# Expert phase: per-tile slots for gates and row ids, earlier release of the input tile, and reordered weight cuts at expert boundaries

A Trainium2 kernel in raw Bass, reviewed for correctness before it was run.

## The reference

~~~python
import numpy as np
import jax
import jax.numpy as jnp
def _softmax(x, axis=-1):
    return jax.nn.softmax(x, axis=axis)
def _gelu(x):
    return jax.nn.gelu(x, approximate=True)
def _silu(x):
    return jax.nn.silu(x)
def _sigmoid(x):
    return jax.nn.sigmoid(x)
def _layernorm(x, axis=-1, eps=1e-05):
    m = jnp.mean(x, axis=axis, keepdims=True)
    v = jnp.var(x, axis=axis, keepdims=True)
    return (x - m) / jnp.sqrt(v + eps)
def _scatter_add(tgt, idx, src, axis=0):
    return tgt.at[idx].add(src)
def _segment_sum(src, seg, n):
    return jax.ops.segment_sum(src, seg, n)
kernel_name = 'mk_pixart_resid_d1_seqx_r4_12a65c'
def setup_inputs(seed: int=0):
    np.random.seed(seed)
    _w = jnp.asarray
    def _rec_inputs():
        import jax
        import jax.numpy as jnp
        _rk = jax.random.key(seed)
        x = -0.0002928 + 1 * jax.random.normal(jax.random.fold_in(_rk, 1), (16, 256, 512), jnp.float32)
        _lenS = 256 - jax.random.randint(jax.random.fold_in(_rk, 7), (16,), 0, max(1, 256 // 4) + 1, jnp.int32)
        _lenS2 = 256 - jax.random.randint(jax.random.fold_in(_rk, 8), (16,), 0, max(1, 256 // 4) + 1, jnp.int32)
        _ctx_2048P = jax.random.normal(jax.random.fold_in(_rk, 11), (16, 16, 512), jnp.float32)
        _ctx_2048c = jax.random.dirichlet(jax.random.fold_in(_rk, 511), 0.3 * jnp.ones((16,), jnp.float32), (16, 256))
        _ctx_2048t = jnp.einsum('bsk,bkd->bsd', _ctx_2048c, _ctx_2048P)
        _ctx_2048t = _ctx_2048t * jax.lax.rsqrt(jnp.mean(jnp.square(_ctx_2048t)) + 1e-12) * 0.953939
        ctx_2048 = -1.39393e-06 + 0.999914 * (_ctx_2048t + 0.3 * jax.random.normal(jax.random.fold_in(_rk, 611), (16, 256, 512), jnp.float32))
        itok_B_779_1933 = jax.random.randint(jax.random.fold_in(_rk, 12), (16,), 779, 1934, jnp.int32)
        return (x, ctx_2048, itok_B_779_1933)
    x, ctx_2048, itok_B_779_1933 = _rec_inputs()
    def _L0_xcond_setup():
        import jax, jax.numpy as jnp
        import numpy as np
        NUM_HEADS = 8
        HEAD_DIM = 64
        AVG_K_LENGTH = 20
        SCALE = 1.0 / (HEAD_DIM ** 0.5 * float(np.log(AVG_K_LENGTH)))
        key = jax.random.key(seed)
        k1, k2, k3, k4 = jax.random.split(key, 4)
        B, HD, LQ, LK = (4, NUM_HEADS * HEAD_DIM, 512, 512)
        q = jax.random.normal(k1, (B, HD, LQ), dtype=jnp.float32)
        k = jax.random.normal(k2, (B, HD, LK), dtype=jnp.float32)
        v = jax.random.normal(k3, (B, HD, LK), dtype=jnp.float32)
        k_length = jax.random.randint(k4, (B,), 128, LK + 1, dtype=jnp.int32)
        return {'q': q, 'k': k, 'v': v, 'k_length': k_length}
    _L0_xcond_all = _L0_xcond_setup()
    _L0_xcond_in = {k: v for k, v in _L0_xcond_all.items() if k in ()}
    del _L0_xcond_all
    def _L0_ffn_setup():
        import jax, jax.numpy as jnp
        import numpy as np
        import math
        D_MODEL = 512
        D_FF = 2048
        NUM_EXPERTS = 8
        TOP_K = 2
        CAPACITY_FACTOR = 1.25
        BATCH, SEQ = (4, 512)
        def _moe_forward(x, Wg, w1, w2):
            B, T, d = x.shape
            S = B * T
            E, K = (NUM_EXPERTS, TOP_K)
            C = math.ceil(CAPACITY_FACTOR * S * K / E)
            xr = x.reshape(S, d)
            probs = jax.nn.softmax(xr @ Wg, axis=-1)
            gate_vals, expert_idx = jax.lax.top_k(probs, K)
            flat_e = expert_idx.reshape(-1)
            oh = jax.nn.one_hot(flat_e, E, dtype=jnp.int32)
            pos = jnp.sum((jnp.cumsum(oh, axis=0) - 1) * oh, axis=1)
            kept = pos < C
            i = jnp.arange(S * K)
            slot = i % K * S + i // K
            sentinel = S * K
            pos_w = jnp.where(kept, pos, C)
            dispatch_mask = jnp.full((E, C), sentinel, dtype=jnp.int32)
            dispatch_mask = dispatch_mask.at[flat_e, pos_w].set(slot.astype(jnp.int32), mode='drop')
            combine_weights = (gate_vals * kept.reshape(S, K)).T
            dispatched = xr[dispatch_mask.reshape(-1) % S].reshape(E, C, d)
            h = jax.nn.relu(jnp.einsum('ecd,edf->ecf', dispatched, w1))
            expert_out = jnp.einsum('ecf,efd->ecd', h, w2)
            rerouted = jnp.zeros((S * K + 1, d), dtype=expert_out.dtype)
            rerouted = rerouted.at[dispatch_mask.reshape(-1)].set(expert_out.reshape(-1, d))
            rerouted = rerouted[:-1].reshape(K, S, d)
            out = jnp.einsum('ks,ksm->sm', combine_weights, rerouted)
            return out.reshape(B, T, d)
        key = jax.random.key(seed)
        k1, k2, k3, k4 = jax.random.split(key, 4)
        x = jax.random.normal(k1, (BATCH, SEQ, D_MODEL), dtype=jnp.float32)
        Wg = jax.random.normal(k2, (D_MODEL, NUM_EXPERTS), dtype=jnp.float32) * 0.02
        w1 = jax.random.normal(k3, (NUM_EXPERTS, D_MODEL, D_FF), dtype=jnp.float32) * 0.02
        w2 = jax.random.normal(k4, (NUM_EXPERTS, D_FF, D_MODEL), dtype=jnp.float32) * 0.02
        return {'x': x, 'Wg': Wg, 'w1': w1, 'w2': w2}
    _L0_ffn_all = _L0_ffn_setup()
    _L0_ffn_in = {k: v for k, v in _L0_ffn_all.items() if k in ('Wg', 'w1', 'w2')}
    del _L0_ffn_all
    return {'x': x, 'ctx_2048': ctx_2048, 'itok_B_779_1933': itok_B_779_1933, 'L0_ffn_Wg': _L0_ffn_in['Wg'], 'L0_ffn_w1': _L0_ffn_in['w1'], 'L0_ffn_w2': _L0_ffn_in['w2']}
def reference(x, ctx_2048, itok_B_779_1933, L0_ffn_Wg, L0_ffn_w1, L0_ffn_w2):
    import jax
    import jax.numpy as jnp
    def _L0_xcond_ref(q, k, v, k_length):
        import jax, jax.numpy as jnp
        import numpy as np
        NUM_HEADS = 8
        HEAD_DIM = 64
        AVG_K_LENGTH = 20
        SCALE = 1.0 / (HEAD_DIM ** 0.5 * float(np.log(AVG_K_LENGTH)))
        b, hd, lq = q.shape
        lk = k.shape[-1]
        d = hd // NUM_HEADS
        qh = q.reshape(b, NUM_HEADS, d, lq)
        kh = k.reshape(b, NUM_HEADS, d, lk)
        vh = v.reshape(b, NUM_HEADS, d, lk)
        s = SCALE * jnp.log(k_length.astype(jnp.float32))[:, None, None, None]
        attn = jnp.einsum('bhdq,bhdk->bhqk', qh, kh)
        attn = jax.nn.softmax(s * attn, axis=-1)
        out = jnp.einsum('bhqk,bhdk->bhdq', attn, vh)
        return out.reshape(b, hd, lq)
    def _L0_ffn_ref(x, Wg, w1, w2):
        import jax, jax.numpy as jnp
        import numpy as np
        import math
        D_MODEL = 512
        D_FF = 2048
        NUM_EXPERTS = 8
        TOP_K = 2
        CAPACITY_FACTOR = 1.25
        BATCH, SEQ = (4, 512)
        def _moe_forward(x, Wg, w1, w2):
            B, T, d = x.shape
            S = B * T
            E, K = (NUM_EXPERTS, TOP_K)
            C = math.ceil(CAPACITY_FACTOR * S * K / E)
            xr = x.reshape(S, d)
            probs = jax.nn.softmax(xr @ Wg, axis=-1)
            gate_vals, expert_idx = jax.lax.top_k(probs, K)
            flat_e = expert_idx.reshape(-1)
            oh = jax.nn.one_hot(flat_e, E, dtype=jnp.int32)
            pos = jnp.sum((jnp.cumsum(oh, axis=0) - 1) * oh, axis=1)
            kept = pos < C
            i = jnp.arange(S * K)
            slot = i % K * S + i // K
            sentinel = S * K
            pos_w = jnp.where(kept, pos, C)
            dispatch_mask = jnp.full((E, C), sentinel, dtype=jnp.int32)
            dispatch_mask = dispatch_mask.at[flat_e, pos_w].set(slot.astype(jnp.int32), mode='drop')
            combine_weights = (gate_vals * kept.reshape(S, K)).T
            dispatched = xr[dispatch_mask.reshape(-1) % S].reshape(E, C, d)
            h = jax.nn.relu(jnp.einsum('ecd,edf->ecf', dispatched, w1))
            expert_out = jnp.einsum('ecf,efd->ecd', h, w2)
            rerouted = jnp.zeros((S * K + 1, d), dtype=expert_out.dtype)
            rerouted = rerouted.at[dispatch_mask.reshape(-1)].set(expert_out.reshape(-1, d))
            rerouted = rerouted[:-1].reshape(K, S, d)
            out = jnp.einsum('ks,ksm->sm', combine_weights, rerouted)
            return out.reshape(B, T, d)
        return _moe_forward(x, Wg, w1, w2)
    x = x + _L0_xcond_ref(_layernorm(x, axis=-1), ctx_2048, ctx_2048, itok_B_779_1933)
    x = x + _L0_ffn_ref(_layernorm(x, axis=-1), L0_ffn_Wg, L0_ffn_w1, L0_ffn_w2)
    return x
_drawn_inputs = setup_inputs
def setup_inputs(seed=0):
    import zlib
    import numpy as np
    out = dict(_drawn_inputs(seed))
    spreads = {}
    factors = {}
    for name, (base, spread) in spreads.items():
        noise = np.random.default_rng([zlib.crc32(name.encode()), seed]).standard_normal(out[name].shape)
        drawn = base * np.exp(spread * noise) if base else spread * noise
        out[name] = jnp.asarray(drawn.astype(out[name].dtype))
    for name, factor in factors.items():
        out[name] = (out[name] * factor).astype(out[name].dtype)
    return out
~~~

## The kernel before

This version passed the check below.

Parts that the change does not touch are left out, as marked.

~~~python
from contextlib import ExitStack
import concourse.bass as bass
import numpy as np
from concourse import mybir
F32 = mybir.dt.float32
F32R = mybir.dt.float32r
I32 = mybir.dt.int32
U32 = mybir.dt.uint32
ALU = mybir.AluOpType
ACT = mybir.ActivationFunctionType
AX = mybir.AxisListType.X
P = 128
B, CH, D = 16, 256, 512
HEADS = 8
HD = CH // HEADS
HPG = P // HD
G = B * CH // P
S = B * CH
NC4 = D // P
E, TOPK, FF = 8, 2, 2048
CAP = -(-5 * S * TOPK // (4 * E))
T = 256
TILES = CAP // T
NF = FF // P
ROW = 528
GATE0, IDCOL = D, D + E
EPS = 1e-5
SCALE = 1.0 / (64 ** 0.5 * float(np.log(20)))
U = 8
STACK = 3 * HD
MROWS = 2 * HPG
PIECES = 16
NRAW = 4
PREP, LOADX = -2, -3
ST, PV, OUT, LN = 2, 3, 4, 5
class Slot:
# ... lines 37 to 47 left out
    def ring(self, lag, ring):
        return (self.k - lag) % ring
    def wait(self, eng, sem, lag, each=1, minus=0, ahead=False):
        if not isinstance(self.it, int):
            eng.wait_ge(sem, self.it * (U * each) + ((self.k - lag + 1) * each - minus))
# ... lines 53 to 64 left out
def layer(nc, x, ctx, klen, wg, w1, w2, out, disp):
# ... lines 66 to 68 left out
    with nc.sbuf_tensor("totals", [P, E], I32) as totals:
        attention_and_dispatch(nc, x_rows, ctx_rows, klen, wg, out_rows, disp, totals)
        experts(nc, w1, w2, out_rows, disp, totals)
def attention_and_dispatch(nc, x_rows, ctx_rows, klen, wg, out_rows, disp, totals):
    with ExitStack() as stack:
        def sb(name, shape, dt=F32):
            return stack.enter_context(nc.sbuf_tensor(name, shape, dt))
        def sem(name):
            return stack.enter_context(nc.semaphore(name))
# ... lines 78 to 137 left out
        ps_s = [stack.enter_context(nc.psum_tensor(f"ps_s{i}", [P, D], F32)) for i in range(2)]
        ps_t = [stack.enter_context(nc.psum_tensor(f"ps_t{i}", [P, D], F32)) for i in range(2)]
        ps_o = stack.enter_context(nc.psum_tensor("ps_o", [P, D], F32))
        ps_l = stack.enter_context(nc.psum_tensor("ps_l", [P, D], F32))
        ps_a = stack.enter_context(nc.psum_tensor("ps_a", [P, D], F32))
        ps_b = stack.enter_context(nc.psum_tensor("ps_b", [P, D], F32))
# ... lines 144 to 216 left out
        @block.gpsimd
        def _(pool):
            nc.gpsimd.memset(ident[:], 0.0).then_inc(zeroed, 1)
            nc.gpsimd.memset(ones[:], 1.0).then_inc(zeroed, 1)
            nc.gpsimd.memset(nhalf[:], -0.5).then_inc(pool_const, 1)
            nc.gpsimd.memset(zeros[:], 0).then_inc(zeros_ready, 1)
            pool.wait_ge(zeros_ready, 1)
            nc.gpsimd.iota(tok_i[:], [[P, G]], base=0, channel_multiplier=1).then_inc(pool_const, 1)
            nc.gpsimd.iota(e_i[:], [[1, E]], base=0, channel_multiplier=0).then_inc(pool_const, 1)
            pool.wait_ge(zeroed, 2)
            nc.gpsimd.affine_select(out=ident[:], in_=ident[:], compare_op=ALU.not_equal, fill=1.0, base=0,
                                    pattern=[[-1, P]], channel_multiplier=1).then_inc(pool_const, 1)
            nc.gpsimd.affine_select(out=earlier[:], in_=ones[:], compare_op=ALU.is_gt, fill=0.0, base=0,
                                    pattern=[[1, P]], channel_multiplier=-1).then_inc(pool_const, 1)
            pool.wait_ge(pool_const, 5)
            pool.wait_ge(dve_const, 1)
            for part in range(2):
                if part:
                    pool.wait_ge(zeroed, 3)
                nc.gpsimd.affine_select(out=sel[STACK:P], in_=sel[STACK:P], compare_op=ALU.not_equal, fill=1.0,
                                        base=-HPG * part, pattern=[[-1, HPG], [0, D]],
                                        channel_multiplier=1).then_inc(zeroed, 1)
            for s in slots(pool):
                if s.has(PREP):
                    i = s.ring(PREP, 2)
                    s.wait(pool, veps1, PREP)
                    nc.gpsimd.tensor_tensor(st1[i][:, 9:10], st1[i][:, 8:9], nhalf[:], ALU.pow).then_inc(rstd1, 1)
                    if s.has(PREP + 2):
                        pool.wait_ge(stack_ld[s.ring(PREP + 2, 4)], s.rounds(PREP + 2, 4) * (16 * 24))
                    s.wait(pool, khi_ready, PREP)
                    nc.gpsimd.tensor_tensor(klo[i][:], ct[s.ring(PREP, 4)][:], khi[i][:].bitcast(F32),
                                            ALU.subtract).then_inc(klo_ready, 1)
                    s.wait(pool, qhi_ready, PREP)
                    nc.gpsimd.tensor_tensor(qlo[i][:], qf[:], qhi[i][:].bitcast(F32),
                                            ALU.subtract).then_inc(qlo_ready, 1)
                i9 = s.ring(9, 4) // 2
                b9 = s.it * (U // 2) + ((s.k - 9) // 2 + 1)
                if s.k % 2 and s.has(9):
                    pool.wait_ge(rt["rowd"], b9)
                    pool.wait_ge(rt["gate"], b9)
                    nc.gpsimd.tensor_tensor(rowi[i9][:], rowd[i9][:], zeros[:], ALU.add
                                            ).then_inc(rt["rowi"], 1)
                    pool.wait_ge(rt["rowi"], b9)
                if s.has(OUT):
                    s.wait(pool, veps2, OUT)
                    i = s.ring(OUT, 2)
                    nc.gpsimd.tensor_tensor(st2[i][:, 9:10], st2[i][:, 8:9], nhalf[:], ALU.pow).then_inc(rstd2, 1)
                if s.k % 2 and s.has(9):
                    pool.wait_ge(fill_st, 16 * E)
                    for half in range(2):
                        for k in range(TOPK):
                            r = s.ring(9 - half, 8)
                            nc.gpsimd.indirect_dma_start(
                                out=disp[:, :], in_=xrow[r][:], in_offset=None,
                                out_offset=bass.IndirectOffsetOnAxis(
                                    ap=rowi[i9][:, TOPK * half + k:TOPK * half + k + 1].bitcast(U32), axis=0),
                                bounds_check=E * CAP - 1, oob_is_err=False).then_inc(row_st[r], 16)
                    for half in range(2):
                        pool.wait_ge(row_st[s.ring(9 - half, 8)], s.rounds(9 - half, 8) * (16 * TOPK))
        @block.scalar
        def _(act):
# ... lines 278 to 321 left out
        def _(dve):
# ... lines 323 to 329 left out
            dve.wait_ge(dve_const, 2)
            nc.vector.memset(fill[:, IDCOL:IDCOL + 1].bitcast(I32), S).then_inc(dve_const, 1)
            dve.wait_ge(const_ld, 32)
            nc.vector.tensor_copy(klen_f[:], klen_i[:]).then_inc(dve_const, 1)
# ... lines 334 to 336 left out
            dve.wait_ge(dve_const, 5)
            nc.vector.tensor_scalar(e_row0[:], e_f[:], float(CAP), None, ALU.mult).then_inc(dve_const, 1)
            dve.wait_ge(sharp_ln, 1)
            nc.vector.tensor_scalar(sharp[:], sharp[:], SCALE, None, ALU.mult).then_inc(dve_const, 1)
            dve.wait_ge(zeroed, 4)
            for i in range(4):
                nc.vector.tensor_copy(kst[i][STACK:P], sel[STACK:P]).then_inc(sel_ready, 1)
            dve.wait_ge(dve_const, 7)
            def bcast(ap, shape):
                return ap.unsqueeze(len(shape) - 1).to_broadcast(shape)
            for s in slots(dve):
                def batch(lag):
                    return s.it * (U // 2) + ((s.k - lag) // 2 + 1)
                for j in range(HPG):
# ... lines 351 to 358 left out
                    if s.has(0):
                        for c in range(NC4):
# ... lines 361 to 363 left out
                            nc.vector.tensor_reduce(nmax[s.ring(0, 2)][:, c, j:j + 1], ps_s[c % 2][:], AX, ALU.max,
                                                    negate=True).then_inc(max_done, 1)
                    if j == 0 and s.has(OUT):
                        s.wait(dve, lt_done, OUT)
# ... lines 368 to 380 left out
                    if j == 1 and s.has(PREP):
                        i, t = s.ring(PREP, 2), xt[s.ring(PREP, 8)]
                        nc.vector.bn_aggr(st1[i][:, 6:8], st1[i][:, 0:6]).then_inc(var1, 1)
                        s.wait(dve, var1, PREP)
                        nc.vector.tensor_scalar(st1[i][:, 8:9], st1[i][:, 7:8], EPS, None, ALU.add).then_inc(veps1, 1)
                        s.wait(dve, rstd1, PREP)
                        b = s.it * (U // 2) + (s.k - PREP) // 2
                        nc.vector.tensor_tensor(st1[i][:, 10:11], st1[i][:, 9:10], sharp[:, bass.ds(b, 1)],
                                                ALU.mult).then_inc(rs1, 1)
                        s.wait(dve, rs1, PREP)
                        s.wait(dve, qlo_ready, PREP + 1)
                        nc.vector.tensor_scalar(qf[:], t[:], st1[i][:, 6:7], st1[i][:, 10:11],
                                                ALU.subtract, ALU.mult).then_inc(q_ready, 1)
                    if j == 2 and s.has(OUT):
                        i = s.ring(OUT, 2)
                        s.wait(dve, r_done, OUT)
                        s.wait(dve, o_saved, OUT)
                        nc.vector.tensor_tensor(o_sb[:], ps_a[:], o_sb[:], ALU.mult).then_inc(scaled, 1)
                        s.wait(dve, scaled, OUT)
                        if s.has(OUT + 2):
                            dve.wait_ge(x1_st[i], s.rounds(OUT + 2, 2) * 16)
                        nc.vector.tensor_tensor(x1[i][:], o_sb[:], xt[s.ring(OUT, 8)][:], ALU.add).then_inc(x1_ready, 1)
                        s.wait(dve, x1_ready, OUT)
                        nc.vector.bn_stats(st2[i][:, 0:6], x1[i][:]).then_inc(stat2, 1)
                    if j == 3 and s.has(OUT):
                        i = s.ring(OUT, 2)
                        nc.vector.bn_aggr(st2[i][:, 6:8], st2[i][:, 0:6]).then_inc(var2, 1)
                        s.wait(dve, var2, OUT)
                        nc.vector.tensor_scalar(st2[i][:, 8:9], st2[i][:, 7:8], EPS, None, ALU.add).then_inc(veps2, 1)
                    if j == 3 and s.has(0):
                        i = s.ring(0, 2)
# ... lines 412 to 417 left out
                    if j == 3 and s.has(OUT):
# ... lines 419 to 422 left out
                        nc.vector.tensor_scalar(xrow[r][:, 0:D], x1[i][:], st2[i][:, 6:7], st2[i][:, 9:10],
                                                ALU.subtract, ALU.mult).then_inc(x2_ready, 1)
                    if j == 1 and s.k % 2 and s.has(7):
                        n = batch(7)
# ... lines 427 to 432 left out
                    if j == 0 and s.k % 2 == 0 and s.has(8):
# ... lines 434 to 441 left out
                        dve.wait_ge(rt["pr"], n)
                        nc.vector.tensor_copy(before[:, 0, :], counted[:]).then_inc(rt["first"], 1)
                        for h in range(2):
                            nc.vector.max(top[:, h, :], pr[:, h, :]).then_inc(rt["top"], 1)
# ... lines 446 to 461 left out
                        dve.wait_ge(rt["picked"], n)
                        dve.wait_ge(rt["first"], n)
                        nc.vector.tensor_tensor(before[:, 1, :], before[:, 0, :], picked[:, 0, :], ALU.add
                                                ).then_inc(rt["before"], 1)
                        dve.wait_ge(rt["before"], n)
                        nc.vector.tensor_tensor(counted[:], before[:, 1, :], picked[:, 1, :], ALU.add
                                                ).then_inc(rt["counted"], 1)
                        dve.wait_ge(rt["counted"], n)
                    if j == 3 and s.k % 2 == 0 and s.has(8):
                        n = batch(8)
                        dve.wait_ge(rt["pos"], n)
                        pos = ps_b[:, 0:2 * E].rearrange("p (h e) -> p h e", h=2)
                        nc.vector.tensor_scalar(over[:], pos, float(CAP), float(1 << 20), ALU.is_ge, ALU.mult
                                                ).then_inc(rt["over"], 1)
                        nc.vector.tensor_tensor(place[:], pos, e_row0[:].unsqueeze(1).to_broadcast([P, 2, E]), ALU.add
                                                ).then_inc(rt["place0"], 1)
                        dve.wait_ge(rt["over"], n)
                        dve.wait_ge(rt["place0"], n)
                        nc.vector.tensor_tensor(place[:], place[:], over[:], ALU.add).then_inc(rt["place"], 1)
                        dve.wait_ge(rt["place"], n)
                        for h in range(2):
                            nc.vector.tensor_tensor(chosen[:, h], hot[:, h],
                                                    place[:, h, :].unsqueeze(1).to_broadcast([P, TOPK, E]), ALU.mult
                                                    ).then_inc(rt["chosen"], 1)
                        dve.wait_ge(rt["chosen"], n * 2)
# ... lines 487 to 490 left out
                        for h in range(2):
                            last = nc.vector.tensor_tensor(xrow[s.ring(8 - h, 8)][:, GATE0:GATE0 + E], pr[:, h, :],
                                                           picked[:, h, :], ALU.mult)
                        last.then_inc(rt["gate"], 1)
            dve.wait_ge(total_done, 1)
# ... lines 496 to 498 left out
        def _(pe):
# ... lines 500 to 502 left out
            for s in slots(pe):
                for j in range(HPG):
                    for c in range(NC4):
                        cols = slice(P * c, P * c + P)
                        if s.has(0):
# ... lines 508 to 511 left out
                            nc.tensor.matmul(ps_s[c % 2][:], qst[i][0:STACK, j, cols], kst[i][0:STACK, j, :],
                                             start=True, stop=True).then_inc(s_done, 1)
                        if s.has(ST):
                            i = s.ring(ST, 4)
# ... lines 516 to 518 left out
                            nc.tensor.matmul(ps_t[c % 2][:], kst[i][0:STACK + MROWS, j, cols],
                                             qst[i][0:STACK + MROWS, j, :], start=True, stop=True).then_inc(st_done, 1)
                    if s.has(PV):
                        i = s.ring(PV, 2)
# ... lines 523 to 544 left out
                    if j == 0 and s.has(1):
# ... lines 546 to 548 left out
                        for c in range(NC4):
                            last = nc.tensor.matmul(ps_b[0:HD, P * c:P * c + P], nmax_hl[s.ring(1, 2)][:, c, :], ident[:],
                                                    start=True, stop=True)
                        last.then_inc(m_done, 1)
                    if j == 1 and s.has(0):
# ... lines 554 to 570 left out
                    if j == 2 and s.has(OUT):
                        s.wait(pe, vt_ready, 0)
                        s.wait(pe, linv_ready, OUT)
                        for c in range(NC4):
                            for h in range(HPG):
                                last = nc.tensor.matmul(
                                    ps_a[HD * h:HD * h + HD, P * c:P * c + P],
                                    linv[s.ring(OUT, 2)][:, c, h:h + 1].to_broadcast([P, HD]),
                                    ident[:], start=True, stop=True)
                        last.then_inc(r_done, 1)
                    if j == 2 and s.k % 2 == 0 and s.has(8):
                        n = s.it * (U // 2) + ((s.k - 8) // 2 + 1)
                        s.wait(pe, x2t_ready, LN)
                        s.wait(pe, lg_saved, LN + 1)
                        s.wait(pe, mrow_ready, 1)
                        pe.wait_ge(rt["before"], n)
                        pos = ps_b[:, 0:2 * E]
                        nc.tensor.matmul(pos, earlier[:], picked[:].rearrange("p h e -> p (h e)"), start=True, stop=False)
                        nc.tensor.matmul(pos, ones[:], before[:].rearrange("p h e -> p (h e)"), start=False, stop=True
                                         ).then_inc(rt["pos"], 1)
                    if j == 3 and s.has(LN):
                        s.wait(pe, x2t_ready, LN)
                        if s.k % 2 == 0 and s.has(8):
                            n = s.it * (U // 2) + ((s.k - 8) // 2 + 1)
                            pe.wait_ge(rt["place0"], n)
                        for c in range(NC4):
                            last = nc.tensor.matmul(ps_b[:, 0:E], x2t[:, P * c:P * c + P], wg_sb[:, c, :],
                                                    start=(c == 0), stop=(c == NC4 - 1))
                        last.then_inc(lg_done, 1)
            pe.wait_ge(rt["counted"], B)
            pe.wait_ge(scaled, G)
            nc.tensor.matmul(ps_a[:, 0:E], ones[:], counted[:], start=True, stop=True).then_inc(total_done, 1)
def experts(nc, w1, w2, out_rows, disp, totals):
    N = E * TILES
    with ExitStack() as stack:
        def sb(name, shape, dt=F32):
            return stack.enter_context(nc.sbuf_tensor(name, shape, dt))
        def sem(name):
            return stack.enter_context(nc.semaphore(name))
        ident = sb("ident2", [P, P])
        w1hi = sb("w1hi", [P, NC4, FF], F32R)
        w1lo = sb("w1lo", [P, NC4, FF], F32R)
        w2hi = sb("w2hi", [P, NF, D], F32R)
        w2lo = sb("w2lo", [P, NF, D], F32R)
        raw = [sb(f"raw{i}", [P, 2 * D]) for i in range(NRAW)]
        xin = sb("xin", [P, 2, ROW])
        xhi = sb("xhi", [P, NC4, T], F32R)
        xlo = sb("xlo", [P, NC4, T], F32R)
        hhi = sb("hhi", [P, NF, T], F32R)
        hlo = sb("hlo", [P, NF, T], F32R)
        gates = sb("gates", [P, 2, E])
        ids = sb("ids", [P, 2], I32)
        zeros = sb("zeros2", [P, 2], I32)
        turn = [sb(f"turn{h}", [P, 1], I32) for h in range(2)]
        y = [sb(f"y{h}", [P, D]) for h in range(2)]
        ps_x = [stack.enter_context(nc.psum_tensor(f"ps_x{i}", [P, 2, T], F32)) for i in range(2)]
        ps_h = [stack.enter_context(nc.psum_tensor(f"ps_h{i}", [P, 2, T], F32)) for i in range(4)]
        ps_y = [stack.enter_context(nc.psum_tensor(f"ps_y{i}", [P, D], F32)) for i in range(2)]
        zeroed = sem("zeroed2")
        ident_ready = sem("ident_ready")
        raw_ld = [sem(f"raw_ld{i}") for i in range(NRAW)]
        xin_ld = sem("xin_ld")
        w_hi = sem("w_hi")
        w_ready = sem("w_ready")
        xt_done = sem("xt_done")
        xhi_ready = sem("xhi_ready")
        xlo_ready = sem("xlo_ready")
        gates_kept = sem("gates_kept")
        ids_kept = sem("ids_kept")
        turn_taken = sem("turn_taken")
        h_done = sem("h_done")
        hhi_ready = sem("hhi_ready")
        h_ready = sem("h_ready")
        y_done = sem("y_done")
        y_ready = sem("y_ready")
        y_added = sem("y_added")
        disp_t = disp.rearrange("(n h p) w -> n p h w", h=2, p=P)
        w1_p = w1.rearrange("e (c p) f -> e c p f", p=P)
        w2_p = w2.rearrange("e (f p) d -> e p f d", p=P)
        HALF = FF // 2
        def piece(t1, t2, i):
            if i < 8:
                return t1[:, i % NC4, HALF * (i // NC4):HALF * (i // NC4) + HALF]
            f = 2 * (i - 8)
            return t2[:, f:f + 2, :].rearrange("p f d -> p (f d)")
        def rows_of(eng, e):
            return eng.value_load(totals[0:1, bass.ds(e, 1)], min_val=0, max_val=S)
        block = stack.enter_context(nc.Block())
        @block.sync
        def _(sp):
            def weights(e, pieces, first):
                for i in pieces:
                    if not (first and i < NRAW):
                        sp.wait_ge(w_ready, e * PIECES + (i - NRAW + 1))
                    if i < 8:
                        src = w1_p[bass.ds(e, 1), i % NC4, :, HALF * (i // NC4):HALF * (i // NC4) + HALF].rearrange(
                            "e p f -> (e p) f")
                        dst = raw[i % NRAW][:]
                    else:
                        f = 2 * (i - 8)
                        src = w2_p[bass.ds(e, 1), :, f:f + 2, :].rearrange("e p f d -> (e p) f d")
                        dst = raw[i % NRAW][:].rearrange("p (f d) -> p f d", f=2)
                    sp.dma_start(dst, src).then_inc(raw_ld[i % NRAW], 16)
            def tile_in(n, first=False):
                if not first:
                    sp.wait_ge(xt_done, n * 2)
                    sp.wait_ge(gates_kept, n)
                    sp.wait_ge(ids_kept, n)
                sp.dma_start(xin[:], disp_t[bass.ds(n, 1)].rearrange("n p h w -> (n p) h w")).then_inc(xin_ld, 16)
            tile_in(0, first=True)
            weights(0, range(PIECES), True)
            with sp.Fori(1, E) as e:
                weights(e, range(NRAW), False)
                with sp.Fori(1, TILES + 1) as t:
                    tile_in((e - 1) * TILES + t)
                weights(e, range(NRAW, PIECES), False)
            with sp.Fori(1, TILES) as t:
                tile_in((E - 1) * TILES + t)
        @block.gpsimd
        def _(pool):
            nc.gpsimd.memset(zeros[:], 0).then_inc(zeroed, 1)
            nc.gpsimd.memset(ident[:], 0.0).then_inc(zeroed, 1)
            pool.wait_ge(zeroed, 2)
            nc.gpsimd.affine_select(out=ident[:], in_=ident[:], compare_op=ALU.not_equal, fill=1.0, base=0,
                                    pattern=[[-1, P]], channel_multiplier=1).then_inc(ident_ready, 1)
            def tile(n, first=False):
                if not first:
                    pool.wait_ge(turn_taken, n * 2)
                pool.wait_ge(xin_ld, n * 16 + 16)
                nc.gpsimd.tensor_tensor(ids[:], xin[:, :, IDCOL].bitcast(I32), zeros[:], ALU.add).then_inc(ids_kept, 1)
                pool.wait_ge(ids_kept, n + 1)
                for h in range(2):
                    pool.wait_ge(y_ready, n * 2 + (h + 1))
                    nc.gpsimd.tensor_tensor(turn[h][:], ids[:, h:h + 1], zeros[:, 0:1], ALU.add).then_inc(turn_taken, 1)
                    nc.gpsimd.indirect_dma_start(
                        out=out_rows[:, :], in_=y[h][:], in_offset=None,
                        out_offset=bass.IndirectOffsetOnAxis(ap=ids[:, h:h + 1].bitcast(U32), axis=0),
                        bounds_check=S - 1, oob_is_err=False, compute_op=ALU.add).then_inc(y_added, 16)
                    pool.wait_ge(y_added, n * 32 + 16 * (h + 1))
            tile(0, first=True)
            with pool.Fori(1, N) as n:
                tile(n)
        @block.scalar
        def _(act):
            def cut(e, i):
                act.wait_ge(raw_ld[i % NRAW], e * (16 * PIECES // NRAW) + 16 * (i // NRAW + 1))
                nc.scalar.activation(piece(w1hi, w2hi, i), raw[i % NRAW][:], ACT.Copy).then_inc(w_hi, 1)
            def x_in(n):
                for i in range(2):
                    act.wait_ge(xt_done, n * 2 + (i + 1))
                    nc.scalar.activation(xhi[:, 2 * i:2 * i + 2, :], ps_x[i][:], ACT.Copy).then_inc(xhi_ready, 1)
            def tile(n, e=None, free=True):
                for f in range(NF // 2):
                    act.wait_ge(h_done, n * 8 + (f + 1))
                    nc.scalar.activation(hhi[:, 2 * f:2 * f + 2, :], ps_h[f % 4][:], ACT.Relu).then_inc(hhi_ready, 1)
                    if e is not None:
                        if free and f == 0:
                            act.wait_ge(y_done, n * 2)
                        cut(e, 8 + f)
            def later_tiles(e):
                rows = rows_of(act, e)
                with act.Fori(1, TILES) as t:
                    n = e * TILES + t
                    x_in(n)
                    with act.If(rows > t * T):
                        tile(n)
                    with act.Else():
                        act.wait_ge(hhi_ready, n * 8)
                        act.sem_inc(hhi_ready, 8)
            x_in(0)
            for i in range(8):
                cut(0, i)
            tile(0, 0, free=False)
            later_tiles(0)
            with act.Fori(1, E) as e:
                for i in range(8):
                    cut(e, i)
                x_in(e * TILES)
                tile(e * TILES, e)
                later_tiles(e)
        @block.vector
        def _(dve):
            def cut(e, i):
                dve.wait_ge(w_hi, e * PIECES + (i + 1))
                nc.vector.tensor_tensor(piece(w1lo, w2lo, i), raw[i % NRAW][:], piece(w1hi, w2hi, i).bitcast(F32),
                                        ALU.subtract).then_inc(w_ready, 1)
            def x_in(n):
                for i in range(2):
                    dve.wait_ge(xhi_ready, n * 2 + (i + 1))
                    nc.vector.tensor_tensor(xlo[:, 2 * i:2 * i + 2, :], ps_x[i][:],
                                            xhi[:, 2 * i:2 * i + 2, :].bitcast(F32), ALU.subtract).then_inc(xlo_ready, 1)
            def y_half(n, e, h):
                dve.wait_ge(y_done, n * 2 + (h + 1))
                dve.wait_ge(gates_kept, n + 1)
                nc.vector.tensor_scalar(y[h][:], ps_y[h][:], gates[:, h, bass.ds(e, 1)], None, ALU.mult
                                        ).then_inc(y_ready, 1)
            def y_out_first(n, e, free=True):
                for h in range(2):
                    if free:
                        dve.wait_ge(y_added, n * 32 + (16 * h - 16))
                    y_half(n, e, h)
            def y_out(n, e, t, rows):
                for h in range(2):
                    with dve.If(rows > t * T + P * h):
                        dve.wait_ge(y_added, n * 32 + (16 * h - 16))
                        y_half(n, e, h)
                    with dve.Else():
                        dve.wait_ge(y_ready, n * 2 + h)
                        dve.sem_inc(y_ready, 1)
            def keep_gates(n, first=False):
                if not first:
                    dve.wait_ge(y_ready, n * 2)
                dve.wait_ge(xin_ld, n * 16 + 16)
                nc.vector.tensor_copy(gates[:], xin[:, :, GATE0:GATE0 + E]).then_inc(gates_kept, 1)
            def h_low(n, e=None):
                for f in range(NF // 2):
                    dve.wait_ge(hhi_ready, n * 8 + (f + 1))
                    nc.vector.scalar_tensor_tensor(hlo[:, 2 * f:2 * f + 2, :], ps_h[f % 4][:], 0.0,
                                                   hhi[:, 2 * f:2 * f + 2, :].bitcast(F32), ALU.max, ALU.subtract
                                                   ).then_inc(h_ready, 1)
                    if e is not None:
                        cut(e, 8 + f)
            def later_h_low(n, t, rows):
                with dve.If(rows > t * T):
                    h_low(n)
                with dve.Else():
                    dve.wait_ge(h_ready, n * 8)
                    dve.sem_inc(h_ready, 8)
            def later_tiles(e, first=False):
                rows = rows_of(dve, e)
                x_in(e * TILES + 1)
                y_out_first(e * TILES, e, free=not first)
                keep_gates(e * TILES + 1)
                later_h_low(e * TILES + 1, 1, rows)
                with dve.Fori(2, TILES) as t:
                    n = e * TILES + t
                    x_in(n)
                    y_out(n - 1, e, t - 1, rows)
                    keep_gates(n)
                    later_h_low(n, t, rows)
            x_in(0)
            for i in range(8):
                cut(0, i)
            keep_gates(0, first=True)
            h_low(0, 0)
            later_tiles(0, first=True)
            with dve.Fori(1, E) as e:
                for i in range(8):
                    cut(e, i)
                x_in(e * TILES)
                y_out(e * TILES - 1, e - 1, TILES - 1, rows_of(dve, e - 1))
                keep_gates(e * TILES)
                h_low(e * TILES, e)
                later_tiles(e)
            y_out(N - 1, E - 1, TILES - 1, rows_of(dve, E - 1))
        @block.tensor
        def _(pe):
            pe.wait_ge(ident_ready, 1)
            def x_in(n, first=False):
                pe.wait_ge(xin_ld, n * 16 + 16)
                if not first:
                    pe.wait_ge(xlo_ready, n * 2)
                for i in range(2):
                    for c in range(2):
                        for h in range(2):
                            k = 2 * i + c
                            last = nc.tensor.transpose(ps_x[i][:, c, P * h:P * h + P], xin[:, h, P * k:P * k + P], ident[:])
                    last.then_inc(xt_done, 1)
            def up(n, e=None, first=False):
                pe.wait_ge(xlo_ready, n * 2 + 2)
                for f in range(NF):
                    if e is not None and f % 8 == 0:
                        pe.wait_ge(w_ready, e * PIECES + (NC4 * (f // 8) + NC4))
                    if f % 2 == 0 and not (first and f < 8):
                        pe.wait_ge(h_ready, n * 8 + (f // 2 - 3))
                    fs = slice(P * f, P * f + P)
                    to = ps_h[f // 2 % 4][:, f % 2, :]
                    for c in range(NC4):
                        nc.tensor.matmul(to, w1hi[:, c, fs], xhi[:, c, :], start=(c == 0), stop=False)
                        nc.tensor.matmul(to, w1hi[:, c, fs], xlo[:, c, :], start=False, stop=False)
                        last = nc.tensor.matmul(to, w1lo[:, c, fs], xhi[:, c, :], start=False, stop=(c == NC4 - 1))
                    if f % 2:
                        last.then_inc(h_done, 1)
            def down(n, h, e=None, first=False):
                if not first:
                    pe.wait_ge(y_ready, n * 2 + (h - 1))
                hs = slice(P * h, P * h + P)
                for f in range(NF):
                    if h == 0 and f % 2 == 0:
                        pe.wait_ge(h_ready, n * 8 + (f // 2 + 1))
                        if e is not None:
                            pe.wait_ge(w_ready, e * PIECES + (8 + f // 2 + 1))
                    nc.tensor.matmul(ps_y[h][:], hhi[:, f, hs], w2hi[:, f, :], start=(f == 0), stop=False)
                    nc.tensor.matmul(ps_y[h][:], hhi[:, f, hs], w2lo[:, f, :], start=False, stop=False)
                    last = nc.tensor.matmul(ps_y[h][:], hlo[:, f, hs], w2hi[:, f, :], start=False, stop=(f == NF - 1))
                last.then_inc(y_done, 1)
            def later_tile(e, t, rows, next_in=True):
                n = e * TILES + t
                with pe.If(rows > t * T):
                    up(n)
                with pe.Else():
                    pe.wait_ge(h_done, n * 8)
                    pe.sem_inc(h_done, 8)
                if next_in:
                    x_in(n + 1)
                for h in range(2):
                    with pe.If(rows > t * T + P * h):
                        down(n, h)
                    with pe.Else():
                        pe.wait_ge(y_done, n * 2 + h)
                        pe.sem_inc(y_done, 1)
            x_in(0, first=True)
            up(0, 0, first=True)
            x_in(1)
            down(0, 0, 0, first=True)
            down(0, 1, 0, first=True)
            rows0 = rows_of(pe, 0)
            with pe.Fori(1, TILES) as t:
                later_tile(0, t, rows0)
            with pe.Fori(1, E - 1) as e:
                rows = rows_of(pe, e)
                up(e * TILES, e)
                x_in(e * TILES + 1)
                down(e * TILES, 0, e)
                down(e * TILES, 1, e)
                with pe.Fori(1, TILES) as t:
                    later_tile(e, t, rows)
            up(N - TILES, E - 1)
# ... lines 899 to 901 left out
            rows7 = rows_of(pe, E - 1)
            with pe.Fori(1, TILES - 1) as t:
                later_tile(E - 1, t, rows7)
            later_tile(E - 1, TILES - 1, rows7, next_in=False)
_INS = ["x", "ctx_2048", "itok_B_779_1933", "L0_ffn_Wg", "L0_ffn_w1", "L0_ffn_w2"]
def kernel(**inputs):
    import concourse.bacc as bacc
    from concourse.bass_utils import run_bass_kernel_spmd
    nc = bacc.Bacc("TRN2", target_bir_lowering=False, num_devices=1, dynamic_dma_scratch_size=8192)
    arrays, args = {}, []
    for name in _INS:
        a = np.ascontiguousarray(inputs[name])
        arrays[f"in_{name}"] = a
        args.append(nc.dram_tensor(f"in_{name}", a.shape, mybir.dt.from_np(a.dtype), kind="ExternalInput").ap())
    out = nc.dram_tensor("out_x", (B, CH, D), F32, kind="ExternalOutput").ap()
    disp = nc.dram_tensor("dispatched", (E * CAP, ROW), F32, kind="Internal").ap()
# ... lines 918 to 921 left out
~~~

## The change

The single `xin` buffer used to be held until the previous tile's output had been scaled and added, because `gates` and `ids` each had only one copy. The change gives both one slot per tile of an expert. VectorE and GPSIMD can then copy gates and ids out as soon as a tile lands, and the next load can start earlier. At an expert boundary, ScalarE and VectorE cut four weight pieces, take in the first tile, then cut the other four, so the transposed input is ready sooner.

~~~diff
--- before.py
+++ after.py
@@ -617,10 +617,10 @@
         xhi = sb("xhi", [P, NC4, T], F32R)
         xlo = sb("xlo", [P, NC4, T], F32R)
         hhi = sb("hhi", [P, NF, T], F32R)
         hlo = sb("hlo", [P, NF, T], F32R)
-        gates = sb("gates", [P, 2, E])
-        ids = sb("ids", [P, 2], I32)
+        gates = sb("gates", [P, TILES * 2 * E])
+        ids = sb("ids", [P, TILES, 2], I32)
         zeros = sb("zeros2", [P, 2], I32)
         turn = [sb(f"turn{h}", [P, 1], I32) for h in range(2)]
         y = [sb(f"y{h}", [P, D]) for h in range(2)]
         ps_x = [stack.enter_context(nc.psum_tensor(f"ps_x{i}", [P, 2, T], F32)) for i in range(2)]
@@ -692,25 +692,30 @@
             nc.gpsimd.memset(ident[:], 0.0).then_inc(zeroed, 1)
             pool.wait_ge(zeroed, 2)
             nc.gpsimd.affine_select(out=ident[:], in_=ident[:], compare_op=ALU.not_equal, fill=1.0, base=0,
                                     pattern=[[-1, P]], channel_multiplier=1).then_inc(ident_ready, 1)
-            def tile(n, first=False):
-                if not first:
-                    pool.wait_ge(turn_taken, n * 2)
+            def keep_ids(n, t):
                 pool.wait_ge(xin_ld, n * 16 + 16)
-                nc.gpsimd.tensor_tensor(ids[:], xin[:, :, IDCOL].bitcast(I32), zeros[:], ALU.add).then_inc(ids_kept, 1)
+                nc.gpsimd.tensor_tensor(ids[:, t], xin[:, :, IDCOL].bitcast(I32), zeros[:], ALU.add).then_inc(ids_kept, 1)
+            def add(n, t):
                 pool.wait_ge(ids_kept, n + 1)
                 for h in range(2):
                     pool.wait_ge(y_ready, n * 2 + (h + 1))
-                    nc.gpsimd.tensor_tensor(turn[h][:], ids[:, h:h + 1], zeros[:, 0:1], ALU.add).then_inc(turn_taken, 1)
+                    nc.gpsimd.tensor_tensor(turn[h][:], ids[:, t, h:h + 1], zeros[:, 0:1], ALU.add).then_inc(turn_taken, 1)
                     nc.gpsimd.indirect_dma_start(
                         out=out_rows[:, :], in_=y[h][:], in_offset=None,
-                        out_offset=bass.IndirectOffsetOnAxis(ap=ids[:, h:h + 1].bitcast(U32), axis=0),
+                        out_offset=bass.IndirectOffsetOnAxis(ap=ids[:, t, h:h + 1].bitcast(U32), axis=0),
                         bounds_check=S - 1, oob_is_err=False, compute_op=ALU.add).then_inc(y_added, 16)
                     pool.wait_ge(y_added, n * 32 + 16 * (h + 1))
-            tile(0, first=True)
-            with pool.Fori(1, N) as n:
-                tile(n)
+            keep_ids(0, 0)
+            with pool.Fori(0, E - 1) as e:
+                for t in range(TILES):
+                    keep_ids(e * TILES + (t + 1), (t + 1) % TILES)
+                    add(e * TILES + t, t)
+            for t in range(TILES - 1):
+                keep_ids(N - TILES + t + 1, t + 1)
+                add(N - TILES + t, t)
+            add(N - 1, TILES - 1)
         @block.scalar
         def _(act):
             def cut(e, i):
                 act.wait_ge(raw_ld[i % NRAW], e * (16 * PIECES // NRAW) + 16 * (i // NRAW + 1))
@@ -742,11 +747,13 @@
                 cut(0, i)
             tile(0, 0, free=False)
             later_tiles(0)
             with act.Fori(1, E) as e:
-                for i in range(8):
+                for i in range(4):
                     cut(e, i)
                 x_in(e * TILES)
+                for i in range(4, 8):
+                    cut(e, i)
                 tile(e * TILES, e)
                 later_tiles(e)
         @block.vector
         def _(dve):
@@ -758,31 +765,30 @@
                 for i in range(2):
                     dve.wait_ge(xhi_ready, n * 2 + (i + 1))
                     nc.vector.tensor_tensor(xlo[:, 2 * i:2 * i + 2, :], ps_x[i][:],
                                             xhi[:, 2 * i:2 * i + 2, :].bitcast(F32), ALU.subtract).then_inc(xlo_ready, 1)
-            def y_half(n, e, h):
+            def y_half(n, e, t, h):
                 dve.wait_ge(y_done, n * 2 + (h + 1))
                 dve.wait_ge(gates_kept, n + 1)
-                nc.vector.tensor_scalar(y[h][:], ps_y[h][:], gates[:, h, bass.ds(e, 1)], None, ALU.mult
+                nc.vector.tensor_scalar(y[h][:], ps_y[h][:], gates[:, bass.ds(t * (2 * E) + e + E * h, 1)], None, ALU.mult
                                         ).then_inc(y_ready, 1)
             def y_out_first(n, e, free=True):
                 for h in range(2):
                     if free:
                         dve.wait_ge(y_added, n * 32 + (16 * h - 16))
-                    y_half(n, e, h)
+                    y_half(n, e, 0, h)
             def y_out(n, e, t, rows):
                 for h in range(2):
                     with dve.If(rows > t * T + P * h):
                         dve.wait_ge(y_added, n * 32 + (16 * h - 16))
-                        y_half(n, e, h)
+                        y_half(n, e, t, h)
                     with dve.Else():
                         dve.wait_ge(y_ready, n * 2 + h)
                         dve.sem_inc(y_ready, 1)
-            def keep_gates(n, first=False):
-                if not first:
-                    dve.wait_ge(y_ready, n * 2)
+            def keep_gates(n, t):
                 dve.wait_ge(xin_ld, n * 16 + 16)
-                nc.vector.tensor_copy(gates[:], xin[:, :, GATE0:GATE0 + E]).then_inc(gates_kept, 1)
+                nc.vector.tensor_copy(gates[:, bass.ds(t * (2 * E), 2 * E)].rearrange("p (h e) -> p h e", h=2),
+                                      xin[:, :, GATE0:GATE0 + E]).then_inc(gates_kept, 1)
             def h_low(n, e=None):
                 for f in range(NF // 2):
                     dve.wait_ge(hhi_ready, n * 8 + (f + 1))
                     nc.vector.scalar_tensor_tensor(hlo[:, 2 * f:2 * f + 2, :], ps_h[f % 4][:], 0.0,
@@ -798,29 +804,31 @@
                     dve.sem_inc(h_ready, 8)
             def later_tiles(e, first=False):
                 rows = rows_of(dve, e)
                 x_in(e * TILES + 1)
+                keep_gates(e * TILES + 1, 1)
                 y_out_first(e * TILES, e, free=not first)
-                keep_gates(e * TILES + 1)
                 later_h_low(e * TILES + 1, 1, rows)
                 with dve.Fori(2, TILES) as t:
                     n = e * TILES + t
                     x_in(n)
+                    keep_gates(n, t)
                     y_out(n - 1, e, t - 1, rows)
-                    keep_gates(n)
                     later_h_low(n, t, rows)
             x_in(0)
             for i in range(8):
                 cut(0, i)
-            keep_gates(0, first=True)
+            keep_gates(0, 0)
             h_low(0, 0)
             later_tiles(0, first=True)
             with dve.Fori(1, E) as e:
-                for i in range(8):
+                for i in range(4):
                     cut(e, i)
                 x_in(e * TILES)
+                keep_gates(e * TILES, 0)
+                for i in range(4, 8):
+                    cut(e, i)
                 y_out(e * TILES - 1, e - 1, TILES - 1, rows_of(dve, e - 1))
-                keep_gates(e * TILES)
                 h_low(e * TILES, e)
                 later_tiles(e)
             y_out(N - 1, E - 1, TILES - 1, rows_of(dve, E - 1))
         @block.tensor
~~~

## The check

The check is the build for the chip, then a run in the instruction-level simulator with its race detector on. The run must end, and the outputs must be finite and agree with the reference within bounds. The ways it can end:

A. it passes
B. a data race: two accesses to the same memory (SBUF, PSUM or DRAM) that nothing orders, a PSUM bank conflict among them
C. a semaphore race: a wait that different increments can meet, or an increment or clear that is not ordered with a wait and can change what the wait sees
D. deadlock or hang: instructions wait on each other for ever, whether the build finds the cycle, the simulator stops, or the run times out
E. NaN or inf turns up in an output or on the way
F. wrong values: finite, but they differ from the reference by more than the check allows
G. a read of memory that was never written or still holds another tile's data, or an access out of bounds
H. the build refuses the kernel: no space, an operand or instruction that the hardware rules do not allow, or a check of the builder such as low-precision accumulation
I. the chip stops the program with an error

## The review, before the run

Constants: CAP = 1280, T = 256, TILES = 5, E = 8, N = 40.

**`xin`.** SP writes it. PE, VectorE and GPSIMD read it. `tile_in(n)` still waits for `xt_done` 2n, `gates_kept` n and `ids_kept` n, so all three readers of tile n-1 are finished. Only one load is in flight, so `xin_ld` at 16n+16 is unambiguous.

**GPSIMD counts.** `keep_ids(0)` runs first. The loop over e = 0..6 keeps 1..35 and adds 0..34. The tail keeps 36..39 and adds 35..38, then adds 39. That is 40 of each. Slots agree: tile 5e+t uses t, and `(t + 1) % TILES` wraps 35 to slot 0.

**Deadlock.** `add(n)` now sits behind `keep_ids(n+1)`, which needs tile n+1 loaded.
- That load needs `ids_kept` n+1, `gates_kept` n+1 and PE's transposes of tile n.
- `keep_ids(n)` follows only `add(n-2)`. That needs `y_out(n-2)`, which VectorE runs before `x_in(n)`.
- `keep_gates(n)` now precedes `y_out(n-1)`.
- VectorE's `y_out(n)` wait on `y_added` needs `add(n-1)`, hence tile n, which is long loaded. No cycle.

**Expert boundary.** SP issues weights 0..3, then five tiles ending with 5e, then weights 4..15. Cuts 0..3 need only the first group and `x_in(5e)` needs the fifth tile. Cuts 4..7 need loads released by `w_ready` 16e+1 to 16e+4, which cuts 0..3 supply. ScalarE and VectorE use the same order.
- `w1` reuse is safe: the previous expert's `up` is finished or skipped before cut 0, as before.
- `w2` reuse is unchanged: ScalarE waits for `y_done` at f = 0.

**`gates`.** `keep_gates` writes column 16t + 8h + e. `y_half` reads `t * (2 * E) + e + E * h`, at most 79 of 80. The wait on `gates_kept` n+1 orders write before read. A slot returns after five tiles, by which time `y_ready`, `y_added` and the next `y_out` have ordered the old read. Dropping the `y_ready` wait in `keep_gates` is therefore covered.

**`ids`.** The offset read by the indirect DMA is closed by `wait_ge(y_added, ...)`. The read by the `turn` operation of tile n is followed by `keep_ids(n+2)`. SP sees that increment before it loads tile n+3, and `keep_ids(n+5)` waits for a later load. The five-slot ring is safe without `turn_taken`.

**`turn`, the place to trust least.** `turn[h]` is rewritten by every tile, and no wait on `turn_taken` remains. Between `turn[0]` of n and of n+1, GPSIMD waits on `xin_ld` for tile n+2, which follows SP's wait for the same `ids_kept` n+2, and on three more things:
- `ids_kept` n+2, which was incremented before `add(n)`;
- `y_ready` 2n+3;
- `y_added`, raised by the DMA issued just behind the first write.

So this write-after-write rests on GPSIMD order or on the DMA behind it. The Trainium skill's GPSIMD Engine Reference warns about one instruction reading partitions that a different core wrote. Here each core rewrites its own 16 partitions with a 4-byte value nobody reads, so the result cannot be wrong. A detector that demands a semaphore for any same-engine overwrite would report it. The old code's explicit same-engine waits make that possible.

**PSUM.** `ps_x` is still handed from PE to ScalarE to VectorE through `xt_done`, `xhi_ready` and `xlo_ready`. `ps_y` reuse still follows `y_ready`. The moved `x_in` touches no other bank.

**Semaphores.** The `Else` branches still wait before `sem_inc`. `turn_taken` is now only incremented.

**Build and values.** `gates` grows to 320 bytes and `ids` to 40 per partition, with the phase near 198,000 bytes, which fits. The scalar operand stays [P, 1] fp32. Skipped halves still carry id S and are dropped by `bounds_check=S - 1`. Arithmetic is unchanged.

Only the `turn` overwrite lacks a semaphore of its own. Program order on one engine, with a completed DMA in between, probably suffices.

Chances: A 0.56, B 0.33, C 0.03, D 0.04, E 0.005, F 0.01, G 0.005, H 0.015, I 0.005.

Forecast: A

## The result

The version failed with a data race.

~~~text
RaceCondition: Single-core race (core 0)
WRITE(turn0) without proper synchronization with prior op WRITE(turn0) which is Pool instruction #229, but this WRITE is only synchronized with Pool instructions through #228.
Prior Instruction I-10200 :  PL TensorTensor wait:S[y_ready]>=R[Pool_tmp_10197] out=[dt.int32@turn0_set:[[1, 128], [1, 1]]] in=[dt.int32@ids_set:[[10, 128], [1, 1]], dt.int32@zeros2_set:[[2, 128], [1, 1]]] op=AluOpType.add  update:S[turn_taken]++1
Current Instruction I-10233 :  PL TensorTensor wait:S[y_ready]>=R[Pool_tmp_10230] out=[dt.int32@turn0_set:[[1, 128], [1, 1]]] in=[dt.int32@ids_set+2:[[10, 128], [1, 1]], dt.int32@zeros2_set:[[2, 128], [1, 1]]] op=AluOpType.add  update:S[turn_taken]++1
~~~

## The repair

A later version passed the same check. Against the failing version:

~~~diff
--- before.py
+++ after.py
@@ -700,18 +700,19 @@
                 pool.wait_ge(ids_kept, n + 1)
                 for h in range(2):
                     pool.wait_ge(y_ready, n * 2 + (h + 1))
                     nc.gpsimd.tensor_tensor(turn[h][:], ids[:, t, h:h + 1], zeros[:, 0:1], ALU.add).then_inc(turn_taken, 1)
                     nc.gpsimd.indirect_dma_start(
                         out=out_rows[:, :], in_=y[h][:], in_offset=None,
                         out_offset=bass.IndirectOffsetOnAxis(ap=ids[:, t, h:h + 1].bitcast(U32), axis=0),
                         bounds_check=S - 1, oob_is_err=False, compute_op=ALU.add).then_inc(y_added, 16)
                     pool.wait_ge(y_added, n * 32 + 16 * (h + 1))
+                    pool.wait_ge(turn_taken, n * 2 + (h + 1))
             keep_ids(0, 0)
             with pool.Fori(0, E - 1) as e:
                 for t in range(TILES):
                     keep_ids(e * TILES + (t + 1), (t + 1) % TILES)
                     add(e * TILES + t, t)
             for t in range(TILES - 1):
                 keep_ids(N - TILES + t + 1, t + 1)
                 add(N - TILES + t, t)
             add(N - 1, TILES - 1)
~~~

## Why

**The fault.** `add` writes `turn[h]` once per tile and half. After the change, nothing waits for the previous write of the same buffer.
- The writing line is `nc.gpsimd.tensor_tensor(turn[h][:], ids[:, t, h:h + 1], zeros[:, 0:1], ALU.add).then_inc(turn_taken, 1)`.
- The change removed `pool.wait_ge(turn_taken, n * 2)`. From then on `turn_taken` was counted up and never waited on.

**A second guard went with it.** In the old `tile(n)`, GPSIMD issued the ids copy of tile n and then `pool.wait_ge(ids_kept, n + 1)`. That wait named an instruction issued after the `turn` writes of tile n-1.

The change runs the copies one tile ahead, and GPSIMD's order becomes:
1. `keep_ids(n+1)`
2. `turn[0]` of n, its DMA, `turn[1]` of n, its DMA
3. `keep_ids(n+2)`
4. `turn[0]` of n+1

In `add(n+1)` the same line asks for `ids_kept` at n+2. `keep_ids(n+1)` already supplies that, and it sits just in front of the first `turn[0]` write. The load path gives no more: `xin_ld` for tile n+2 follows SP's wait for `ids_kept` n+2, which is the same increment.

**The message.** The prior write reads `ids_set` at offset 0 and the current one reads `ids_set+2`. These are h = 0 of slots t = 0 and t = 1, so they are neighbouring tiles. Both `y_ready` waits compare against a register, which fits the body of `pool.Fori`. The message does not show which trip it was.

The detector credits the second write with GPSIMD instructions through #228, while the first write is #229. This one-instruction gap is what the order above predicts if #228 is `keep_ids(n+1)`. The numbering is not printed, so that identification is an inference. The message does settle that neither `y_ready` nor the wait on `y_added` earned credit for #229. By the same order no wait covers the previous write of `turn[1]` either, though the tool stopped at `turn0`.

**The repair.** It is one line, `pool.wait_ge(turn_taken, n * 2 + (h + 1))`, after the DMA wait of each half.
- `turn_taken` rises by one per half, and before `add(n)` it stands at 2n. The awaited value is therefore reached exactly by the write just issued.
- Only GPSIMD increments it, so no other increment can meet the wait.
- Each `turn[h]` write is known complete before GPSIMD goes on, for every n.

The repaired run passes and no other line differs, so this line decides the matter. It supplies the missing order rather than hiding a report. No printed line reads `turn`, however, so no output value was at stake.

The five-slot `gates` and `ids`, the earlier `keep_gates` and the reordered weight cuts are untouched by the repair. They are in the version that passes.

**Another repair, not run.** Asking for `ids_kept` n+2 inside `add(n)` would cover the writes that have a `keep_ids` between them. It could not serve `add(N - 1, TILES - 1)`: no `keep_ids` stands between it and the previous `add`, and `ids_kept` stops at N, so a wait there for N + 1 would never end. The wait on `turn_taken` has no such hole.

**Not settled.** Whether the `ids` ring would have passed without the added wait is not shown. The failing run stopped at the report on `turn0`, and the new wait also covers the reads of `ids` by the `turn` writes.

## On a chip

Probably only the checker objects. The Trainium skill's GPSIMD Engine Reference says each core serves its own 16 partitions of every instruction and starts the next when its share is finished, so each partition of `turn` is rewritten by the core that wrote it. No printed line reads `turn`; no chip run is shown.

## The review in hindsight

The review named the cause, the `turn` overwrite with no wait left on `turn_taken`, but chose A and gave B 0.33. It also found that the `ids_kept` wait was met by an increment made "before `add(n)`", which fits the #228 of the message.

The wrong step is the close: "Program order on one engine, with a completed DMA in between, probably suffices." Two things were assumed there: that the detector accepts queue order, and that a later DMA's completion vouches for an earlier engine write. The DMA names `y`, `ids` and `out_rows`, never `turn`.

The code argued against both assumptions. GPSIMD waits on its own increments elsewhere, as in `pool.wait_ge(zeros_ready, 1)` and `pool.wait_ge(zeroed, 2)`. The version known to pass had `pool.wait_ge(turn_taken, n * 2)` on the very buffer in question. The harmless value was rightly noted, but it bears on the outputs and not on the race detector, which asks whether the two accesses are ordered.

## What to carry to other kernels

When a change removes a wait, list every buffer that the wait ordered, including scratch that nobody reads, and find a new wait for each. A semaphore that is still incremented but no longer awaited marks the place to look. When a copy is moved one trip ahead, work out again which instruction each remaining wait names, because the same count may now be met by one issued before the access it used to cover. In this run of the race check, neither program order on one engine nor a later DMA's completion stood in for a wait on the write's own semaphore.
